# A change to a kernel

A Trainium2 kernel in Tile. Each change is traced through the code before it is run; then its result is given, and at the end why.

## The inputs

From the reference program:

~~~python
kernel_name = 'mk_adj_preln_d2_adj_256_8f8e17'
def setup_inputs(seed: int = 0):
    np.random.seed(seed)
    _w = jnp.asarray
    def _rec_inputs():
        import jax
        import jax.numpy as jnp
        _gk = jax.random.key(seed)
        x = -0.0005207 + 1.001 * jax.random.normal(jax.random.fold_in(_gk, 1), (8, 2048, 256), jnp.float32)
        _w = (1.0 + jnp.arange(2048, dtype=jnp.float32)) ** -0.5
        _w = _w / _w.mean()
        _pij = jnp.clip(0.0078125 * _w[:, None] * _w[None, :], 0.0, 1.0)
        _a = jax.random.uniform(jax.random.fold_in(_gk, 2), (2048, 2048)) < _pij
        adj = _a.astype(jnp.int32)
        return x, adj
    x, adj = _rec_inputs()
    def _L0_gnn_setup():
        import jax, jax.numpy as jnp
        import numpy as np
        import math
        CHUNK = 256
        NUM_HEADS = 4
        EPS = 1e-05
        key = jax.random.key(seed)
        ks = jax.random.split(key, 12)
        B, N, F = (4, 2048, 256)
        x = jax.random.normal(ks[0], (B, N, F), dtype=jnp.float32)
        adj_matrix = jax.random.randint(ks[1], (N, N), 0, 2, dtype=jnp.int32)
        s = 1.0 / math.sqrt(F)
        Wq = jax.random.normal(ks[2], (F, F), dtype=jnp.float32) * s
        bq = jnp.zeros((F,), dtype=jnp.float32)
        Wk = jax.random.normal(ks[3], (F, F), dtype=jnp.float32) * s
        bk = jnp.zeros((F,), dtype=jnp.float32)
        Wv = jax.random.normal(ks[4], (F, F), dtype=jnp.float32) * s
        bv = jnp.zeros((F,), dtype=jnp.float32)
        Wo = jax.random.normal(ks[5], (F, F), dtype=jnp.float32) * s
        bo = jnp.zeros((F,), dtype=jnp.float32)
        gamma = jnp.ones((F,), dtype=jnp.float32)
        beta = jnp.zeros((F,), dtype=jnp.float32)
        return {'x': x, 'adj_matrix': adj_matrix, 'Wq': Wq, 'bq': bq, 'Wk': Wk, 'bk': bk, 'Wv': Wv, 'bv': bv, 'Wo': Wo, 'bo': bo, 'gamma': gamma, 'beta': beta}
    _L0_gnn_all = _L0_gnn_setup()
    _L0_gnn_in = {k: v for k, v in _L0_gnn_all.items() if k in ('Wq', 'bq', 'Wk', 'bk', 'Wv', 'bv', 'Wo', 'bo', 'gamma', 'beta', )}
    del _L0_gnn_all
    def _L1_gnn_setup():
        import jax, jax.numpy as jnp
        import numpy as np
        IN_F = 256
        OUT_F = 256
        ALPHA = 0.01
        NEG_INF = -1000000000.0
        key = jax.random.key(seed)
        k_inp, k_adj, k_W, k_a = jax.random.split(key, 4)
        inp = jax.random.normal(k_inp, (8, 2048, IN_F), dtype=jnp.float32)
        adj = jax.random.randint(k_adj, (2048, 2048), 0, 2, dtype=jnp.int32)
        gain = 1.414
        lim_W = gain * np.sqrt(6.0 / (IN_F + OUT_F))
        W = jax.random.uniform(k_W, (IN_F, OUT_F), minval=-lim_W, maxval=lim_W, dtype=jnp.float32)
        lim_a = gain * np.sqrt(6.0 / (2 * OUT_F + 1))
        a = jax.random.uniform(k_a, (2 * OUT_F, 1), minval=-lim_a, maxval=lim_a, dtype=jnp.float32)
        return {'inp': inp, 'adj': adj, 'W': W, 'a': a}
    _L1_gnn_all = _L1_gnn_setup()
    _L1_gnn_in = {k: v for k, v in _L1_gnn_all.items() if k in ('W', 'a', )}
    del _L1_gnn_all
    return {
        "x": x,
        "adj": adj,
        "L0_gnn_Wq": _L0_gnn_in["Wq"],
        "L0_gnn_bq": _L0_gnn_in["bq"],
        "L0_gnn_Wk": _L0_gnn_in["Wk"],
        "L0_gnn_bk": _L0_gnn_in["bk"],
        "L0_gnn_Wv": _L0_gnn_in["Wv"],
        "L0_gnn_bv": _L0_gnn_in["bv"],
        "L0_gnn_Wo": _L0_gnn_in["Wo"],
        "L0_gnn_bo": _L0_gnn_in["bo"],
        "L0_gnn_gamma": _L0_gnn_in["gamma"],
        "L0_gnn_beta": _L0_gnn_in["beta"],
        "L1_gnn_W": _L1_gnn_in["W"],
        "L1_gnn_a": _L1_gnn_in["a"],
    }
~~~

## The kernel

This version passes the check below.

~~~python
from contextlib import ExitStack
import concourse.bass as bass
import concourse.tile as tile
from concourse import mybir
from concourse.masks import make_identity
from concourse._compat import with_exitstack
F32 = mybir.dt.float32
BF16 = mybir.dt.bfloat16
I32 = mybir.dt.int32
I8 = mybir.dt.int8
AF = mybir.ActivationFunctionType
ALU = mybir.AluOpType
AX = mybir.AxisListType
PSUM = bass.MemoryType.PSUM
P = 128
EPS = 1e-5
HEADS = 4
CHUNK = 256
CLIP = 10.0
SLOPE = 0.01
SHIFT = 30.0
@with_exitstack
def gnn_two_layers(
    ctx: ExitStack,
    tc: tile.TileContext,
    x: bass.AP,
    adj: bass.AP,
    wq: bass.AP,
    bq: bass.AP,
    wk: bass.AP,
    bk: bass.AP,
    wv: bass.AP,
    bv: bass.AP,
    wo: bass.AP,
    bo: bass.AP,
    gamma: bass.AP,
    beta: bass.AP,
    w1: bass.AP,
    a1: bass.AP,
    out: bass.AP,
):
    nc = tc.nc
    B, N, F = x.shape
    FC = F // P
    DH = F // HEADS
    NP = HEADS // 2
    NT = N // P
    NB = 512
    TB = NB // P
    NNB = N // NB
    NCH = N // CHUNK
    KT = CHUNK // P
    SC = float(DH) ** 0.5
    assert F == 256 and DH == 64 and N % NB == 0 and KT == 2
    const = ctx.enter_context(tc.tile_pool(name="const", bufs=1))
    xpool = ctx.enter_context(tc.tile_pool(name="xpool", bufs=2))
    small = ctx.enter_context(tc.tile_pool(name="small", bufs=4))
    ps = ctx.enter_context(tc.tile_pool(name="ps", bufs=2, space=PSUM))
    def ps_s():
        return ps.tile([P, 2, 512], F32, tag="s", name="ps_s")
    def ps_m():
        return ps.tile([P, 512], F32, tag="m", name="ps_m", bufs=4)
    nc.scalar.preload_act_table_set("natural_log_exp_and_others")
    ident = const.tile([P, P], F32, name="ident")
    make_identity(nc, ident)
    ident_b = const.tile([P, P], BF16, name="ident_b")
    nc.vector.tensor_copy(ident_b, ident)
    neghalf = const.tile([P, TB], F32, name="neghalf")
    nc.gpsimd.memset(neghalf, -0.5)
    negshift = const.tile([P, 1], F32, name="negshift")
    nc.gpsimd.memset(negshift, -SHIFT)
    ones = const.tile([P, DH], F32, name="ones")
    nc.gpsimd.memset(ones, 1.0)
    def row_bcast(pool, src, name):
        t = pool.tile([P, F], F32, name=name)
        nc.sync.dma_start(t, bass.AP(tensor=src.tensor, offset=src.offset, ap=[[0, P], [1, F]]))
        return t
    def column(src, name):
        t = const.tile([P, FC], F32, name=name)
        nc.sync.dma_start(t, src.rearrange("(c p) -> p c", p=P))
        return t
    def load_x(b, nb, tag, bufs):
        t = xpool.tile([P, TB, F], F32, tag=tag, name=tag, bufs=bufs)
        nc.sync.dma_start(t, x[b, nb * NB:(nb + 1) * NB, :].rearrange("(t p) f -> p t f", p=P))
        return t
    bq_c = column(bq, "bq_c")
    bk_c = column(bk, "bk_c")
    bv_r = row_bcast(const, bv, "bv_r")
    wqT = const.tile([P, FC, F], F32, name="wqT")
    wkT = const.tile([P, FC, F], F32, name="wkT")
    wvT = const.tile([P, FC, F], F32, name="wvT")
    woT = const.tile([P, FC, F], F32, name="woT")
    w1s = const.tile([P, FC, F + 2], F32, name="w1s")
    bounds = [const.tile([P, NT, NB], I8, name=f"bound{nb}") for nb in range(NNB)]
    lone = const.tile([P, NT], F32, name="lone")
    g = const.tile([P, NT, F + 1], F32, name="g")
    nc.gpsimd.memset(g[:, :, F:F + 1], 1.0)
    with tc.tile_pool(name="setup", bufs=2) as setup:
        for w, wT in ((wq, wqT), (wk, wkT), (wv, wvT), (wo, woT)):
            raw = setup.tile([P, FC, F], F32, tag="raw", name="raw")
            nc.sync.dma_start(raw, w.rearrange("(c p) f -> p c f", p=P))
            pt = ps_m()
            for di in range(FC):
                for do in range(FC):
                    k = di * FC + do
                    nc.tensor.transpose(pt[:, k * P:(k + 1) * P], raw[:, do, di * P:(di + 1) * P], ident)
            nc.vector.tensor_copy(wT.rearrange("p c f -> p (c f)"), pt)
        for t in range(NT):
            rows = setup.tile([P, N], I32, tag="rows", name="rows", bufs=3)
            nc.sync.dma_start(rows, adj[t * P:(t + 1) * P, :])
            z = setup.tile([P, N], BF16, tag="z", name="z")
            nc.vector.tensor_scalar(z, rows, 0.0, None, op0=ALU.is_equal)
            junk = setup.tile([P, N], BF16, tag="junk", name="junk", bufs=1)
            nc.scalar.activation(junk, z, AF.Copy, accum_out=lone[:, t:t + 1])
            dst = bounds[t // TB]
            for half in range(NT // 8):
                pt = ps.tile([P, 8, P], BF16, tag="m", name="ps_z", bufs=4)
                for k in range(8):
                    m = half * 8 + k
                    nc.tensor.transpose(pt[:, k, :], z[:, m * P:(m + 1) * P], ident_b)
                nc.vector.tensor_scalar(
                    dst[:, half * 8:(half + 1) * 8, (t % TB) * P:(t % TB + 1) * P], pt,
                    -2.0 * CLIP * SC, CLIP * SC, op0=ALU.mult, op1=ALU.add,
                )
        nc.vector.tensor_scalar(lone, lone, float(N), None, op0=ALU.is_equal)
        nc.sync.dma_start(w1s[:, :, 0:F], w1.rearrange("(c p) f -> p c f", p=P))
        for i in range(2):
            a_r = row_bcast(setup, a1[i * F:(i + 1) * F, 0], f"a{i}_r")
            for c in range(FC):
                prod = setup.tile([P, F], F32, tag="prod", name="prod")
                nc.vector.scalar_tensor_tensor(
                    prod, w1s[:, c, 0:F], 1.0, a_r, op0=ALU.mult, op1=ALU.mult,
                    accum_out=w1s[:, c, F + i:F + i + 1],
                )
    work = ctx.enter_context(tc.tile_pool(name="work", bufs=2, reuse_waits="tile"))
    bo_r = row_bcast(const, bo, "bo_r")
    gamma_r = row_bcast(const, gamma, "gamma_r")
    beta_r = row_bcast(const, beta, "beta_r")
    def norm_stats(t4, keep=False):
        stats = small.tile([P, TB, 6], F32, tag="stats", name="stats")
        mv = small.tile([P, TB, 2], F32, tag="mv", name="mv")
        for t in range(TB):
            nc.vector.bn_stats(stats[:, t, :], t4[:, t, :])
            nc.vector.bn_aggr(mv[:, t, :], stats[:, t, :])
        ve = small.tile([P, TB], F32, tag="ve", name="ve")
        nc.vector.tensor_scalar_add(ve, mv[:, :, 1], EPS)
        tag, bufs = ("krn", 2 * NNB) if keep else ("rn", 4)
        rn = small.tile([P, 2, TB], F32, tag=tag, name=tag, bufs=bufs)
        nc.gpsimd.tensor_tensor(rn[:, 0, :], ve, neghalf, op=ALU.pow)
        nc.vector.scalar_tensor_tensor(
            rn[:, 1, :], mv[:, :, 0], -1.0, rn[:, 0, :], op0=ALU.mult, op1=ALU.mult
        )
        return mv, rn
    def norm_relu(dst, src, rn, t):
        nc.scalar.activation(dst, src, AF.Relu, bias=rn[:, 1, t:t + 1], scale=rn[:, 0, t:t + 1])
    def normed_transposed(t4, rn, sums=None):
        hT = work.tile([P, FC, NB], F32, tag="hT", name="hT")
        pts = [ps_m() for _ in range(FC)]
        for t in range(TB):
            hn = work.tile([P, F], F32, tag="hn", name="hn", bufs=3)
            norm_relu(hn, t4[:, t, :], rn, t)
            for c in range(FC):
                nc.tensor.transpose(pts[c][:, t * P:(t + 1) * P], hn[:, c * P:(c + 1) * P], ident)
        if sums is None:
            nc.vector.tensor_copy(hT[:, 0, :], pts[0])
            nc.scalar.activation(hT[:, 1, :], pts[1], AF.Copy)
        else:
            for c in range(FC):
                nc.scalar.activation(hT[:, c, :], pts[c], AF.Copy, accum_out=sums[:, c:c + 1])
        return hT
    def project_qkv(hT, nb, q, k, v):
        cols = slice(nb * NB, (nb + 1) * NB)
        for w, b_c, dst in ((wqT, bq_c, q), (wkT, bk_c, k)):
            for do in range(FC):
                pp = ps_m()
                for di in range(FC):
                    nc.tensor.matmul(
                        pp, w[:, di, do * P:(do + 1) * P], hT[:, di, :], start=di == 0, stop=di == FC - 1
                    )
                nc.scalar.activation(dst[do][:, cols], pp, AF.Identity, bias=b_c[:, do:do + 1])
        for t2 in range(TB // 2):
            pp = ps_m()
            for i in range(2):
                t = 2 * t2 + i
                for di in range(FC):
                    nc.tensor.matmul(
                        pp[:, i * F:(i + 1) * F], hT[:, di, t * P:(t + 1) * P], wvT[:, di, :],
                        start=di == 0, stop=di == FC - 1,
                    )
            t0 = nb * TB + 2 * t2
            nc.vector.tensor_tensor(
                v[:, t0:t0 + 2, :], pp.rearrange("p (i f) -> p i f", i=2),
                bv_r[:, None, :].to_broadcast([P, 2, F]), op=ALU.add,
            )
    def logits(q, k, p, nb, mt):
        s = ps_s()
        for i in range(2):
            nc.tensor.matmul(
                s[:, i, :], k[p][i * DH:(i + 1) * DH, mt * P:(mt + 1) * P],
                q[p][i * DH:(i + 1) * DH, nb * NB:(nb + 1) * NB], start=True, stop=True,
            )
        e = work.tile([P, 2, NB], F32, tag="e", name="e", bufs=6)
        nc.vector.scalar_tensor_tensor(
            e, s, -CLIP * SC, bounds[nb][:, mt, :][:, None, :].to_broadcast([P, 2, NB]),
            op0=ALU.max, op1=ALU.min,
        )
        nc.scalar.activation(e, e, AF.Exp, scale=1.0 / SC)
        return e
    def mix(v, es, ctxT, p, j):
        both = work.tile([P, 2, NB], F32, tag="both", name="both")
        nc.gpsimd.tensor_tensor(both, es[0], es[1], op=ALU.add)
        num = ps_m()
        for kt in range(KT):
            for i in range(2):
                h = 2 * p + i
                nc.tensor.matmul(
                    num[i * DH:(i + 1) * DH, :], v[:, j * KT + kt, h * DH:(h + 1) * DH], es[kt][:, i, :],
                    start=kt == 0, stop=kt == KT - 1,
                )
        total = ps_m()
        for i in range(2):
            nc.tensor.matmul(total[i * DH:(i + 1) * DH, :], ones, both[:, i, :], start=True, stop=True)
        rz = work.tile([P, NB], F32, tag="rz", name="rz")
        nc.scalar.activation(rz, total, AF.Ln)
        nc.scalar.activation(rz, rz, AF.Exp, scale=-1.0)
        if j == 0:
            nc.vector.tensor_tensor(ctxT[:, p, :], num, rz, op=ALU.mult)
        else:
            nc.vector.tensor_tensor(rz, num, rz, op=ALU.mult)
            nc.gpsimd.tensor_tensor(ctxT[:, p, :], ctxT[:, p, :], rz, op=ALU.add)
    def finish_layer0(x4, rn0, ctxT):
        o4 = work.tile([P, TB, F], F32, tag="o4", name="o4", bufs=1)
        for t2 in range(TB // 2):
            pp = ps_m()
            for i in range(2):
                t = 2 * t2 + i
                for c in range(FC):
                    nc.tensor.matmul(
                        pp[:, i * F:(i + 1) * F], ctxT[:, c, t * P:(t + 1) * P], woT[:, c, :],
                        start=c == 0, stop=c == FC - 1,
                    )
            nc.vector.tensor_tensor(
                o4[:, 2 * t2:2 * t2 + 2, :], pp.rearrange("p (i f) -> p i f", i=2),
                bo_r[:, None, :].to_broadcast([P, 2, F]), op=ALU.add,
            )
        for t in range(TB):
            hn = work.tile([P, F], F32, tag="hn", name="hn", bufs=3)
            norm_relu(hn, x4[:, t, :], rn0, t)
            nc.gpsimd.tensor_tensor(o4[:, t, :], o4[:, t, :], hn, op=ALU.add)
        mv, rn = norm_stats(o4)
        for t in range(TB):
            o = o4[:, t, :]
            nc.vector.scalar_tensor_tensor(o, o, mv[:, t, 0:1], gamma_r, op0=ALU.subtract, op1=ALU.mult)
            nc.vector.scalar_tensor_tensor(o, o, rn[:, 0, t:t + 1], beta_r, op0=ALU.mult, op1=ALU.add)
        nc.gpsimd.tensor_tensor(x4, x4, o4, op=ALU.add)
    def start_layer1(x4, nb, sd, sums):
        _, rn = norm_stats(x4)
        hT = normed_transposed(x4, rn, sums[:, nb, :])
        for i in range(TB):
            t = nb * TB + i
            pp = ps_m()[:, 0:F + 2]
            for di in range(FC):
                nc.tensor.matmul(
                    pp, hT[:, di, i * P:(i + 1) * P], w1s[:, di, :], start=di == 0, stop=di == FC - 1
                )
            nc.scalar.activation(g[:, t, 0:F], pp[:, 0:F], AF.Copy)
            nc.vector.tensor_copy(sd[:, :, t], pp[:, F:F + 2])
    def layer1(b, xs, sd, sums):
        hsum = small.tile([P, FC], F32, tag="hsum", name="hsum")
        nc.vector.tensor_reduce(hsum, sums.rearrange("p n c -> p c n"), AX.X, ALU.add)
        pm = ps_m()[:, 0:F]
        for c in range(FC):
            nc.tensor.matmul(
                pm, hsum[:, c:c + 1].to_broadcast([P, P]), w1s[:, c, 0:F], start=c == 0, stop=c == FC - 1
            )
        mean = work.tile([P, F], F32, tag="mean", name="mean", bufs=1)
        nc.scalar.activation(mean, pm, AF.Relu, scale=1.0 / N)
        cd = small.tile([P, 2, NT], F32, tag="cd", name="cd", bufs=2)
        nc.scalar.activation(cd[:, 0, :], sd[:, 1, :], AF.Exp)
        nc.scalar.activation(cd[:, 1, :], sd[:, 1, :], AF.Exp, scale=SLOPE, bias=negshift)
        src = work.tile([P, N], F32, tag="src", name="src", bufs=1)
        for c4 in range(NNB):
            pt = ps_m()
            for i in range(TB):
                t = TB * c4 + i
                nc.tensor.transpose(
                    pt[:, i * P:(i + 1) * P], sd[:, 0, t:t + 1].to_broadcast([P, P]), ident
                )
            nc.scalar.activation(
                src[:, c4 * NB:(c4 + 1) * NB], pt, AF.Exp, scale=1.0 - SLOPE, bias=negshift
            )
        for nb in range(NNB):
            if nb % 2 == 0:
                accs = [a[:, i, :] for a in (ps_s(), ps_s()) for i in range(2)]
            else:
                accs = [ps_m() for _ in range(TB)]
            for j2 in range(NT // 2):
                w = work.tile([P, 2, NB], F32, tag="e", name="w", bufs=6)
                for i in range(2):
                    j = 2 * j2 + i
                    nc.vector.tensor_scalar(
                        w[:, i, :], src[:, nb * NB:(nb + 1) * NB], cd[:, 0, j:j + 1], cd[:, 1, j:j + 1],
                        op0=ALU.mult, op1=ALU.max,
                    )
                nc.vector.scalar_tensor_tensor(
                    w, bounds[nb][:, 2 * j2:2 * j2 + 2, :], 0.0, w, op0=ALU.is_gt, op1=ALU.mult
                )
                for i in range(2):
                    j = 2 * j2 + i
                    for t in range(TB):
                        nc.tensor.matmul(
                            accs[t][:, 0:F + 1], w[:, i, t * P:(t + 1) * P], g[:, j, :],
                            start=j == 0, stop=j == NT - 1,
                        )
            x4 = xs[nb]
            for t in range(TB):
                acc = accs[t]
                rz = small.tile([P, 1], F32, tag="rz1", name="rz1")
                nc.vector.tensor_scalar(rz, acc[:, F:F + 1], 1e-37, None, op0=ALU.max)
                nc.vector.reciprocal(rz, rz)
                r = work.tile([P, F], F32, tag="r", name="r", bufs=2)
                nc.scalar.activation(r, acc[:, 0:F], AF.Relu, scale=rz)
                nc.vector.scalar_tensor_tensor(
                    r, mean, lone[:, nb * TB + t:nb * TB + t + 1], r, op0=ALU.mult, op1=ALU.add
                )
                nc.gpsimd.tensor_tensor(x4[:, t, :], x4[:, t, :], r, op=ALU.add)
            nc.sync.dma_start(out[b, nb * NB:(nb + 1) * NB, :].rearrange("(t p) f -> p t f", p=P), x4)
    def project(b):
        q = [work.tile([P, N], F32, tag=f"q{i}", name=f"q{i}", bufs=1) for i in range(NP)]
        k = [work.tile([P, N], F32, tag=f"k{i}", name=f"k{i}", bufs=1) for i in range(NP)]
        v = work.tile([P, NT, F], F32, tag="v", name="v", bufs=1)
        rns = []
        for nb in range(NNB):
            x4 = load_x(b, nb, "xp", 2)
            _, rn = norm_stats(x4, keep=True)
            project_qkv(normed_transposed(x4, rn), nb, q, k, v)
            rns.append(rn)
        return q, k, v, rns
    qkv = project(0)
    for b in range(B):
        q, k, v, rns = qkv
        sd = small.tile([P, 2, NT], F32, tag="sd", name="sd", bufs=2)
        sums = small.tile([P, NNB, FC], F32, tag="sums", name="sums", bufs=2)
        xs = []
        for nb in range(NNB):
            ctxT = work.tile([P, NP, NB], F32, tag="ctx", name="ctxT")
            ahead = None
            for p in range(NP):
                for j in range(NCH):
                    es = [logits(q, k, p, nb, j * KT + kt) for kt in range(KT)]
                    if ahead is not None:
                        mix(v, ahead[2], ctxT, *ahead[:2])
                    ahead = (p, j, es)
            mix(v, ahead[2], ctxT, *ahead[:2])
            xs.append(load_x(b, nb, "x", NNB))
            finish_layer0(xs[nb], rns[nb], ctxT)
            start_layer1(xs[nb], nb, sd, sums)
        if b + 1 < B:
            qkv = project(b + 1)
        layer1(b, xs, sd, sums)
_INS = [
    "x", "adj", "L0_gnn_Wq", "L0_gnn_bq", "L0_gnn_Wk", "L0_gnn_bk", "L0_gnn_Wv", "L0_gnn_bv",
    "L0_gnn_Wo", "L0_gnn_bo", "L0_gnn_gamma", "L0_gnn_beta", "L1_gnn_W", "L1_gnn_a",
]
def kernel(**inputs):
    import numpy as _np
    import concourse.bacc as _bacc
    import concourse.tile as _tile
    from concourse import mybir as _mybir
    from concourse.bass_utils import run_bass_kernel_spmd as _run
    nc = _bacc.Bacc("TRN2", target_bir_lowering=False, num_devices=1)
    arrays, args = {}, []
    for name in _INS:
        a = _np.ascontiguousarray(inputs[name])
        arrays[f"in_{name}_dram"] = a
        args.append(nc.dram_tensor(f"in_{name}_dram", a.shape, _mybir.dt.from_np(a.dtype), kind="ExternalInput").ap())
    shape = tuple(arrays["in_x_dram"].shape)
    args.append(nc.dram_tensor("out_0_dram", shape, F32, kind="ExternalOutput").ap())
    with _tile.TileContext(nc) as tc:
        gnn_two_layers(tc, *args)
    r = _run(nc, [arrays], core_ids=[0])
    return r.results[0]["out_0_dram"]
~~~

## The check

Each version is built for the chip and then run in the instruction-level simulator with its race detector on. The run must end, and the outputs must be finite and agree with the reference within bounds. A version can fail by a data race, a semaphore race, a deadlock, NaN or inf, wrong values, a read of memory that it has not written, or a refusal by the build. The simulator fills memory that was never written with NaN and refuses most reads of bytes that still belong to an earlier tile. Tile gives a tile its slot at its first write; tiles of one tag take their slots in the order in which the code first writes them, while other ready work may be reordered; a deadlock over slots is found when the kernel is built.

## Change 1, to the kernel above

~~~diff
--- before.py
+++ after.py
@@ -136,102 +136,167 @@
     bo_r = row_bcast(const, bo, "bo_r")
     gamma_r = row_bcast(const, gamma, "gamma_r")
     beta_r = row_bcast(const, beta, "beta_r")
-    def norm_stats(t4, keep=False):
-        stats = small.tile([P, TB, 6], F32, tag="stats", name="stats")
-        mv = small.tile([P, TB, 2], F32, tag="mv", name="mv")
-        for t in range(TB):
-            nc.vector.bn_stats(stats[:, t, :], t4[:, t, :])
-            nc.vector.bn_aggr(mv[:, t, :], stats[:, t, :])
+    def norm_stats(t4, mv, tiles):
+        for t in tiles:
+            stats = small.tile([P, 6], F32, tag="stats", name="stats")
+            nc.vector.bn_stats(stats, t4[:, t, :])
+            nc.vector.bn_aggr(mv[:, t, :], stats)
+    def norm_power(mv, rn):
         ve = small.tile([P, TB], F32, tag="ve", name="ve")
         nc.vector.tensor_scalar_add(ve, mv[:, :, 1], EPS)
-        tag, bufs = ("krn", 2 * NNB) if keep else ("rn", 4)
-        rn = small.tile([P, 2, TB], F32, tag=tag, name=tag, bufs=bufs)
         nc.gpsimd.tensor_tensor(rn[:, 0, :], ve, neghalf, op=ALU.pow)
+    def norm_shift(mv, rn):
         nc.vector.scalar_tensor_tensor(
             rn[:, 1, :], mv[:, :, 0], -1.0, rn[:, 0, :], op0=ALU.mult, op1=ALU.mult
         )
+    def norm_tiles(tag, bufs):
+        mv = small.tile([P, TB, 2], F32, tag="mv", name="mv")
+        rn = small.tile([P, 2, TB], F32, tag=tag, name=tag, bufs=bufs)
         return mv, rn
-    def norm_relu(dst, src, rn, t):
-        nc.scalar.activation(dst, src, AF.Relu, bias=rn[:, 1, t:t + 1], scale=rn[:, 0, t:t + 1])
-    def normed_transposed(t4, rn, sums=None):
-        hT = work.tile([P, FC, NB], F32, tag="hT", name="hT")
-        pts = [ps_m() for _ in range(FC)]
+    def normed(t4, rn, t2):
+        hn = work.tile([P, 2, F], F32, tag="hn", name="hn", bufs=3)
+        for i in range(2):
+            t = 2 * t2 + i
+            nc.scalar.activation(
+                hn[:, i, :], t4[:, t, :], AF.Relu, bias=rn[:, 1, t:t + 1], scale=rn[:, 0, t:t + 1]
+            )
+        return hn
+    def transposed(hns, c):
+        pt = ps_m()
         for t in range(TB):
-            hn = work.tile([P, F], F32, tag="hn", name="hn", bufs=3)
-            norm_relu(hn, t4[:, t, :], rn, t)
+            nc.tensor.transpose(pt[:, t * P:(t + 1) * P], hns[t // 2][:, t % 2, c * P:(c + 1) * P], ident)
+        return pt
+    class Projection:
+        def __init__(self, b):
+            self.b = b
+            self.q = self.k = self.v = None
+            self.x, self.mv, self.rn, self.hns, self.hT = {}, {}, {}, {}, {}
+        def load(self, nb):
+            self.x[nb] = load_x(self.b, nb, "xp", 2)
+            self.mv[nb], self.rn[nb] = norm_tiles("krn", 2 * NNB)
+        def stats(self, nb, tiles):
+            norm_stats(self.x[nb], self.mv[nb], tiles)
+            if tiles[-1] == TB - 1:
+                norm_power(self.mv[nb], self.rn[nb])
+        def shift(self, nb):
+            norm_shift(self.mv[nb], self.rn[nb])
+        def norm(self, nb, t2):
+            self.hns.setdefault(nb, []).append(normed(self.x[nb], self.rn[nb], t2))
+        def turn(self, nb, c):
+            if c == 0:
+                self.hT[nb] = work.tile([P, FC, NB], F32, tag="hT", name="hT")
+            pt = transposed(self.hns[nb], c)
+            if c == 0:
+                nc.vector.tensor_copy(self.hT[nb][:, 0, :], pt)
+            else:
+                nc.scalar.activation(self.hT[nb][:, 1, :], pt, AF.Copy)
+        def tiles(self):
+            self.q = [work.tile([P, N], F32, tag=f"q{i}", name=f"q{i}", bufs=1) for i in range(NP)]
+            self.k = [work.tile([P, N], F32, tag=f"k{i}", name=f"k{i}", bufs=1) for i in range(NP)]
+        def qk(self, nb):
+            cols = slice(nb * NB, (nb + 1) * NB)
+            for w, b_c, dst in ((wqT, bq_c, self.q), (wkT, bk_c, self.k)):
+                for do in range(FC):
+                    pp = ps_m()
+                    for di in range(FC):
+                        nc.tensor.matmul(
+                            pp, w[:, di, do * P:(do + 1) * P], self.hT[nb][:, di, :],
+                            start=di == 0, stop=di == FC - 1,
+                        )
+                    nc.scalar.activation(dst[do][:, cols], pp, AF.Identity, bias=b_c[:, do:do + 1])
+        def values(self, nb):
+            if self.v is None:
+                self.v = work.tile([P, NT, F], F32, tag="v", name="v", bufs=1)
+            for t2 in range(TB // 2):
+                pp = ps_m()
+                for i in range(2):
+                    t = 2 * t2 + i
+                    for di in range(FC):
+                        nc.tensor.matmul(
+                            pp[:, i * F:(i + 1) * F], self.hT[nb][:, di, t * P:(t + 1) * P], wvT[:, di, :],
+                            start=di == 0, stop=di == FC - 1,
+                        )
+                t0 = nb * TB + 2 * t2
+                nc.vector.tensor_tensor(
+                    self.v[:, t0:t0 + 2, :], pp.rearrange("p (i f) -> p i f", i=2),
+                    bv_r[:, None, :].to_broadcast([P, 2, F]), op=ALU.add,
+                )
+        def ready(self, nb):
+            self.load(nb)
+            self.stats(nb, range(TB))
+            self.shift(nb)
+            for t2 in range(TB // 2):
+                self.norm(nb, t2)
             for c in range(FC):
-                nc.tensor.transpose(pts[c][:, t * P:(t + 1) * P], hn[:, c * P:(c + 1) * P], ident)
-        if sums is None:
-            nc.vector.tensor_copy(hT[:, 0, :], pts[0])
-            nc.scalar.activation(hT[:, 1, :], pts[1], AF.Copy)
-        else:
-            for c in range(FC):
-                nc.scalar.activation(hT[:, c, :], pts[c], AF.Copy, accum_out=sums[:, c:c + 1])
-        return hT
-    def project_qkv(hT, nb, q, k, v):
-        cols = slice(nb * NB, (nb + 1) * NB)
-        for w, b_c, dst in ((wqT, bq_c, q), (wkT, bk_c, k)):
-            for do in range(FC):
-                pp = ps_m()
-                for di in range(FC):
+                self.turn(nb, c)
+    class Attention:
+        STEPS = [(nb, p, j) for nb in range(NNB) for p in range(NP) for j in range(NCH)]
+        def __init__(self, proj):
+            self.q, self.k, self.v = proj.q, proj.k, proj.v
+            self.es, self.both, self.num, self.rz, self.ctxT = {}, {}, {}, {}, {}
+        def front(self, n):
+            nb, p, j = self.STEPS[n]
+            ss = []
+            for kt in range(KT):
+                mt = j * KT + kt
+                s = ps_s()
+                for i in range(2):
                     nc.tensor.matmul(
-                        pp, w[:, di, do * P:(do + 1) * P], hT[:, di, :], start=di == 0, stop=di == FC - 1
+                        s[:, i, :], self.k[p][i * DH:(i + 1) * DH, mt * P:(mt + 1) * P],
+                        self.q[p][i * DH:(i + 1) * DH, nb * NB:(nb + 1) * NB], start=True, stop=True,
                     )
-                nc.scalar.activation(dst[do][:, cols], pp, AF.Identity, bias=b_c[:, do:do + 1])
-        for t2 in range(TB // 2):
-            pp = ps_m()
+                ss.append(s)
+            es = self.es[n] = []
+            for kt in range(KT):
+                mt = j * KT + kt
+                e = work.tile([P, 2, NB], F32, tag="e", name="e", bufs=6)
+                nc.vector.scalar_tensor_tensor(
+                    e, ss[kt], -CLIP * SC, bounds[nb][:, mt, :][:, None, :].to_broadcast([P, 2, NB]),
+                    op0=ALU.max, op1=ALU.min,
+                )
+                nc.scalar.activation(e, e, AF.Exp, scale=1.0 / SC)
+                es.append(e)
+            both = self.both[n] = work.tile([P, 2, NB], F32, tag="both", name="both")
+            nc.gpsimd.tensor_tensor(both, es[0], es[1], op=ALU.add)
+        def back(self, n):
+            nb, p, j = self.STEPS[n]
+            es, both = self.es.pop(n), self.both.pop(n)
+            num = self.num[n] = ps_m()
+            for kt in range(KT):
+                for i in range(2):
+                    h = 2 * p + i
+                    nc.tensor.matmul(
+                        num[i * DH:(i + 1) * DH, :], self.v[:, j * KT + kt, h * DH:(h + 1) * DH],
+                        es[kt][:, i, :], start=kt == 0, stop=kt == KT - 1,
+                    )
+            total = ps_m()
             for i in range(2):
-                t = 2 * t2 + i
-                for di in range(FC):
-                    nc.tensor.matmul(
-                        pp[:, i * F:(i + 1) * F], hT[:, di, t * P:(t + 1) * P], wvT[:, di, :],
-                        start=di == 0, stop=di == FC - 1,
-                    )
-            t0 = nb * TB + 2 * t2
-            nc.vector.tensor_tensor(
-                v[:, t0:t0 + 2, :], pp.rearrange("p (i f) -> p i f", i=2),
-                bv_r[:, None, :].to_broadcast([P, 2, F]), op=ALU.add,
-            )
-    def logits(q, k, p, nb, mt):
-        s = ps_s()
-        for i in range(2):
-            nc.tensor.matmul(
-                s[:, i, :], k[p][i * DH:(i + 1) * DH, mt * P:(mt + 1) * P],
-                q[p][i * DH:(i + 1) * DH, nb * NB:(nb + 1) * NB], start=True, stop=True,
-            )
-        e = work.tile([P, 2, NB], F32, tag="e", name="e", bufs=6)
-        nc.vector.scalar_tensor_tensor(
-            e, s, -CLIP * SC, bounds[nb][:, mt, :][:, None, :].to_broadcast([P, 2, NB]),
-            op0=ALU.max, op1=ALU.min,
-        )
-        nc.scalar.activation(e, e, AF.Exp, scale=1.0 / SC)
-        return e
-    def mix(v, es, ctxT, p, j):
-        both = work.tile([P, 2, NB], F32, tag="both", name="both")
-        nc.gpsimd.tensor_tensor(both, es[0], es[1], op=ALU.add)
-        num = ps_m()
-        for kt in range(KT):
-            for i in range(2):
-                h = 2 * p + i
-                nc.tensor.matmul(
-                    num[i * DH:(i + 1) * DH, :], v[:, j * KT + kt, h * DH:(h + 1) * DH], es[kt][:, i, :],
-                    start=kt == 0, stop=kt == KT - 1,
-                )
-        total = ps_m()
-        for i in range(2):
-            nc.tensor.matmul(total[i * DH:(i + 1) * DH, :], ones, both[:, i, :], start=True, stop=True)
-        rz = work.tile([P, NB], F32, tag="rz", name="rz")
-        nc.scalar.activation(rz, total, AF.Ln)
-        nc.scalar.activation(rz, rz, AF.Exp, scale=-1.0)
-        if j == 0:
-            nc.vector.tensor_tensor(ctxT[:, p, :], num, rz, op=ALU.mult)
-        else:
-            nc.vector.tensor_tensor(rz, num, rz, op=ALU.mult)
-            nc.gpsimd.tensor_tensor(ctxT[:, p, :], ctxT[:, p, :], rz, op=ALU.add)
-    def finish_layer0(x4, rn0, ctxT):
-        o4 = work.tile([P, TB, F], F32, tag="o4", name="o4", bufs=1)
-        for t2 in range(TB // 2):
-            pp = ps_m()
+                nc.tensor.matmul(total[i * DH:(i + 1) * DH, :], ones, both[:, i, :], start=True, stop=True)
+            rz = self.rz[n] = work.tile([P, NB], F32, tag="rz", name="rz", bufs=3)
+            nc.scalar.activation(rz, total, AF.Ln)
+            nc.scalar.activation(rz, rz, AF.Exp, scale=-1.0)
+        def close(self, n):
+            nb, p, j = self.STEPS[n]
+            num, rz = self.num.pop(n), self.rz.pop(n)
+            if (p, j) == (0, 0):
+                self.ctxT[nb] = work.tile([P, NP, NB], F32, tag="ctx", name="ctxT")
+            dst = self.ctxT[nb][:, p, :]
+            if j == 0:
+                nc.vector.tensor_tensor(dst, num, rz, op=ALU.mult)
+            else:
+                nc.vector.tensor_tensor(rz, num, rz, op=ALU.mult)
+                nc.gpsimd.tensor_tensor(dst, dst, rz, op=ALU.add)
+    class Between:
+        def __init__(self, nb, proj, attention, sd, sums):
+            self.nb, self.proj, self.attention, self.sd, self.sums = nb, proj, attention, sd, sums
+            self.hn0, self.pp, self.hns = {}, {}, []
+        def load(self):
+            self.x4 = load_x(self.proj.b, self.nb, "x", NNB)
+        def residual(self, t2):
+            self.hn0[t2] = normed(self.x4, self.proj.rn[self.nb], t2)
+        def output(self, t2):
+            ctxT = self.attention.ctxT[self.nb]
+            pp = self.pp[t2] = ps_m()
             for i in range(2):
                 t = 2 * t2 + i
                 for c in range(FC):
@@ -239,125 +304,272 @@
                         pp[:, i * F:(i + 1) * F], ctxT[:, c, t * P:(t + 1) * P], woT[:, c, :],
                         start=c == 0, stop=c == FC - 1,
                     )
+        def take(self, t2):
+            if t2 == 0:
+                self.o4 = work.tile([P, TB, F], F32, tag="o4", name="o4", bufs=1)
+                self.mv, self.rn = norm_tiles("rn", 4)
             nc.vector.tensor_tensor(
-                o4[:, 2 * t2:2 * t2 + 2, :], pp.rearrange("p (i f) -> p i f", i=2),
-                bo_r[:, None, :].to_broadcast([P, 2, F]), op=ALU.add,
+                self.o4[:, 2 * t2:2 * t2 + 2, :], self.pp[t2].rearrange("p (i f) -> p i f", i=2),
+                self.hn0[t2], op=ALU.add,
             )
-        for t in range(TB):
-            hn = work.tile([P, F], F32, tag="hn", name="hn", bufs=3)
-            norm_relu(hn, x4[:, t, :], rn0, t)
-            nc.gpsimd.tensor_tensor(o4[:, t, :], o4[:, t, :], hn, op=ALU.add)
-        mv, rn = norm_stats(o4)
-        for t in range(TB):
-            o = o4[:, t, :]
-            nc.vector.scalar_tensor_tensor(o, o, mv[:, t, 0:1], gamma_r, op0=ALU.subtract, op1=ALU.mult)
-            nc.vector.scalar_tensor_tensor(o, o, rn[:, 0, t:t + 1], beta_r, op0=ALU.mult, op1=ALU.add)
-        nc.gpsimd.tensor_tensor(x4, x4, o4, op=ALU.add)
-    def start_layer1(x4, nb, sd, sums):
-        _, rn = norm_stats(x4)
-        hT = normed_transposed(x4, rn, sums[:, nb, :])
-        for i in range(TB):
-            t = nb * TB + i
-            pp = ps_m()[:, 0:F + 2]
+        def bias(self):
+            nc.vector.tensor_tensor(
+                self.o4, self.o4, bo_r[:, None, :].to_broadcast([P, TB, F]), op=ALU.add
+            )
+        def stats(self, tiles):
+            norm_stats(self.o4, self.mv, tiles)
+            if tiles[-1] == TB - 1:
+                norm_power(self.mv, self.rn)
+        def scaled(self, t):
+            o = self.o4[:, t, :]
+            nc.vector.scalar_tensor_tensor(o, o, self.mv[:, t, 0:1], gamma_r, op0=ALU.subtract, op1=ALU.mult)
+            nc.vector.scalar_tensor_tensor(o, o, self.rn[:, 0, t:t + 1], beta_r, op0=ALU.mult, op1=ALU.add)
+        def add(self, t2):
+            two = slice(2 * t2, 2 * t2 + 2)
+            nc.gpsimd.tensor_tensor(self.x4[:, two, :], self.x4[:, two, :], self.o4[:, two, :], op=ALU.add)
+        def stats1(self, tiles):
+            if tiles[0] == 0:
+                self.mv1, self.rn1 = norm_tiles("rn", 4)
+            norm_stats(self.x4, self.mv1, tiles)
+            if tiles[-1] == TB - 1:
+                norm_power(self.mv1, self.rn1)
+        def shift1(self):
+            norm_shift(self.mv1, self.rn1)
+        def norm1(self, t2):
+            self.hns.append(normed(self.x4, self.rn1, t2))
+        def turn1(self, c):
+            self.pt = transposed(self.hns, c)
+        def keep1(self, c):
+            if c == 0:
+                self.hT = work.tile([P, FC, NB], F32, tag="hT", name="hT")
+            nc.scalar.activation(
+                self.hT[:, c, :], self.pt, AF.Copy, accum_out=self.sums[:, self.nb, c:c + 1]
+            )
+        def values(self, t):
+            pp = self.pp[t] = ps_m()
             for di in range(FC):
                 nc.tensor.matmul(
-                    pp, hT[:, di, i * P:(i + 1) * P], w1s[:, di, :], start=di == 0, stop=di == FC - 1
-                )
-            nc.scalar.activation(g[:, t, 0:F], pp[:, 0:F], AF.Copy)
-            nc.vector.tensor_copy(sd[:, :, t], pp[:, F:F + 2])
-    def layer1(b, xs, sd, sums):
-        hsum = small.tile([P, FC], F32, tag="hsum", name="hsum")
-        nc.vector.tensor_reduce(hsum, sums.rearrange("p n c -> p c n"), AX.X, ALU.add)
-        pm = ps_m()[:, 0:F]
-        for c in range(FC):
-            nc.tensor.matmul(
-                pm, hsum[:, c:c + 1].to_broadcast([P, P]), w1s[:, c, 0:F], start=c == 0, stop=c == FC - 1
+                    pp[:, 0:F + 2], self.hT[:, di, t * P:(t + 1) * P], w1s[:, di, :],
+                    start=di == 0, stop=di == FC - 1,
+                )
+        def keep(self, t):
+            pp = self.pp[t]
+            at = self.nb * TB + t
+            nc.scalar.activation(g[:, at, 0:F], pp[:, 0:F], AF.Copy)
+            nc.vector.tensor_copy(self.sd[:, :, at], pp[:, F:F + 2])
+        def beside(self):
+            return {
+                0: [self.load],
+                2: [lambda: self.residual(0), lambda: self.output(0)],
+                3: [lambda: self.take(0), lambda: self.residual(1), lambda: self.output(1)],
+                4: [lambda: self.take(1), self.bias],
+                5: [lambda: self.stats(range(0, 2))],
+                6: [lambda: self.stats(range(2, 4))],
+                7: [lambda: self.scaled(0), lambda: self.scaled(1), lambda: self.add(0)],
+                8: [lambda: self.scaled(2), lambda: self.scaled(3), lambda: self.add(1)],
+                9: [lambda: self.stats1(range(0, 2))],
+                10: [lambda: self.stats1(range(2, 4))],
+                11: [self.shift1, lambda: self.norm1(0), lambda: self.norm1(1)],
+                12: [lambda: self.turn1(0)],
+                13: [lambda: self.keep1(0), lambda: self.turn1(1)],
+                14: [lambda: self.keep1(1), lambda: self.values(0)],
+                15: [lambda: self.keep(0), lambda: self.values(1), lambda: self.values(2)],
+                16: [lambda: self.keep(1), lambda: self.keep(2), lambda: self.values(3)],
+                17: [lambda: self.keep(3)],
+            }
+    class Layer1:
+        def __init__(self, b, xs, sd, sums):
+            self.b, self.xs, self.sd, self.sums = b, xs, sd, sums
+            self.src = {}
+        def mean(self):
+            hsum = small.tile([P, FC], F32, tag="hsum", name="hsum")
+            nc.vector.tensor_reduce(hsum, self.sums.rearrange("p n c -> p c n"), AX.X, ALU.add)
+            pm = ps_m()[:, 0:F]
+            for c in range(FC):
+                nc.tensor.matmul(
+                    pm, hsum[:, c:c + 1].to_broadcast([P, P]), w1s[:, c, 0:F], start=c == 0, stop=c == FC - 1
+                )
+            self.average = work.tile([P, F], F32, tag="mean", name="mean", bufs=1)
+            nc.scalar.activation(self.average, pm, AF.Relu, scale=1.0 / N)
+        def targets(self):
+            self.cd = small.tile([P, 2, NT], F32, tag="cd", name="cd", bufs=2)
+            nc.scalar.activation(self.cd[:, 0, :], self.sd[:, 1, :], AF.Exp)
+            nc.scalar.activation(self.cd[:, 1, :], self.sd[:, 1, :], AF.Exp, scale=SLOPE, bias=negshift)
+        def sources(self, nb):
+            pt = ps_m() if nb < 2 or nb % 2 else ps_s()[:, 0, :]
+            for i in range(TB):
+                t = TB * nb + i
+                nc.tensor.transpose(
+                    pt[:, i * P:(i + 1) * P], self.sd[:, 0, t:t + 1].to_broadcast([P, P]), ident
+                )
+            self.src[nb] = work.tile([P, NB], F32, tag="src", name="src")
+            nc.scalar.activation(self.src[nb], pt, AF.Exp, scale=1.0 - SLOPE, bias=negshift)
+        def weights(self, nb, j2):
+            w = work.tile([P, 2, NB], F32, tag="e", name="w", bufs=6)
+            for i in range(2):
+                j = 2 * j2 + i
+                nc.vector.tensor_scalar(
+                    w[:, i, :], self.src[nb], self.cd[:, 0, j:j + 1], self.cd[:, 1, j:j + 1],
+                    op0=ALU.mult, op1=ALU.max,
+                )
+            nc.vector.scalar_tensor_tensor(
+                w, bounds[nb][:, 2 * j2:2 * j2 + 2, :], 0.0, w, op0=ALU.is_gt, op1=ALU.mult
             )
-        mean = work.tile([P, F], F32, tag="mean", name="mean", bufs=1)
-        nc.scalar.activation(mean, pm, AF.Relu, scale=1.0 / N)
-        cd = small.tile([P, 2, NT], F32, tag="cd", name="cd", bufs=2)
-        nc.scalar.activation(cd[:, 0, :], sd[:, 1, :], AF.Exp)
-        nc.scalar.activation(cd[:, 1, :], sd[:, 1, :], AF.Exp, scale=SLOPE, bias=negshift)
-        src = work.tile([P, N], F32, tag="src", name="src", bufs=1)
-        for c4 in range(NNB):
-            pt = ps_m()
-            for i in range(TB):
-                t = TB * c4 + i
-                nc.tensor.transpose(
-                    pt[:, i * P:(i + 1) * P], sd[:, 0, t:t + 1].to_broadcast([P, P]), ident
-                )
-            nc.scalar.activation(
-                src[:, c4 * NB:(c4 + 1) * NB], pt, AF.Exp, scale=1.0 - SLOPE, bias=negshift
-            )
-        for nb in range(NNB):
+            return w
+        def accumulators(self, nb):
             if nb % 2 == 0:
-                accs = [a[:, i, :] for a in (ps_s(), ps_s()) for i in range(2)]
-            else:
-                accs = [ps_m() for _ in range(TB)]
-            for j2 in range(NT // 2):
-                w = work.tile([P, 2, NB], F32, tag="e", name="w", bufs=6)
-                for i in range(2):
-                    j = 2 * j2 + i
-                    nc.vector.tensor_scalar(
-                        w[:, i, :], src[:, nb * NB:(nb + 1) * NB], cd[:, 0, j:j + 1], cd[:, 1, j:j + 1],
-                        op0=ALU.mult, op1=ALU.max,
+                return [a[:, i, :] for a in (ps_s(), ps_s()) for i in range(2)]
+            return [ps_m() for _ in range(TB)]
+        def products(self, accs, w, j2):
+            for i in range(2):
+                j = 2 * j2 + i
+                for t in range(TB):
+                    nc.tensor.matmul(
+                        accs[t][:, 0:F + 1], w[:, i, t * P:(t + 1) * P], g[:, j, :],
+                        start=j == 0, stop=j == NT - 1,
                     )
-                nc.vector.scalar_tensor_tensor(
-                    w, bounds[nb][:, 2 * j2:2 * j2 + 2, :], 0.0, w, op0=ALU.is_gt, op1=ALU.mult
-                )
-                for i in range(2):
-                    j = 2 * j2 + i
-                    for t in range(TB):
-                        nc.tensor.matmul(
-                            accs[t][:, 0:F + 1], w[:, i, t * P:(t + 1) * P], g[:, j, :],
-                            start=j == 0, stop=j == NT - 1,
-                        )
-            x4 = xs[nb]
+        def finish(self, nb, accs):
+            x4 = self.xs[nb]
             for t in range(TB):
                 acc = accs[t]
                 rz = small.tile([P, 1], F32, tag="rz1", name="rz1")
                 nc.vector.tensor_scalar(rz, acc[:, F:F + 1], 1e-37, None, op0=ALU.max)
                 nc.vector.reciprocal(rz, rz)
-                r = work.tile([P, F], F32, tag="r", name="r", bufs=2)
+                r = work.tile([P, F], F32, tag="r", name="r")
                 nc.scalar.activation(r, acc[:, 0:F], AF.Relu, scale=rz)
                 nc.vector.scalar_tensor_tensor(
-                    r, mean, lone[:, nb * TB + t:nb * TB + t + 1], r, op0=ALU.mult, op1=ALU.add
+                    r, self.average, lone[:, nb * TB + t:nb * TB + t + 1], r, op0=ALU.mult, op1=ALU.add
                 )
                 nc.gpsimd.tensor_tensor(x4[:, t, :], x4[:, t, :], r, op=ALU.add)
-            nc.sync.dma_start(out[b, nb * NB:(nb + 1) * NB, :].rearrange("(t p) f -> p t f", p=P), x4)
-    def project(b):
-        q = [work.tile([P, N], F32, tag=f"q{i}", name=f"q{i}", bufs=1) for i in range(NP)]
-        k = [work.tile([P, N], F32, tag=f"k{i}", name=f"k{i}", bufs=1) for i in range(NP)]
-        v = work.tile([P, NT, F], F32, tag="v", name="v", bufs=1)
-        rns = []
-        for nb in range(NNB):
-            x4 = load_x(b, nb, "xp", 2)
-            _, rn = norm_stats(x4, keep=True)
-            project_qkv(normed_transposed(x4, rn), nb, q, k, v)
-            rns.append(rn)
-        return q, k, v, rns
-    qkv = project(0)
+            nc.sync.dma_start(out[self.b, nb * NB:(nb + 1) * NB, :].rearrange("(t p) f -> p t f", p=P), x4)
+    E = mybir.EngineType
+    ctx.enter_context(tc.manual_schedule(engines={E.PE, E.DVE, E.Activation, E.Pool}))
+    STEPS = len(Attention.STEPS)
+    PER = STEPS // NNB
+    proj = Projection(0)
+    proj.tiles()
+    for nb in range(NNB):
+        proj.ready(nb)
+        proj.qk(nb)
+        proj.values(nb)
+    att = Attention(proj)
+    att.front(0)
     for b in range(B):
-        q, k, v, rns = qkv
         sd = small.tile([P, 2, NT], F32, tag="sd", name="sd", bufs=2)
         sums = small.tile([P, NNB, FC], F32, tag="sums", name="sums", bufs=2)
-        xs = []
-        for nb in range(NNB):
-            ctxT = work.tile([P, NP, NB], F32, tag="ctx", name="ctxT")
-            ahead = None
-            for p in range(NP):
-                for j in range(NCH):
-                    es = [logits(q, k, p, nb, j * KT + kt) for kt in range(KT)]
-                    if ahead is not None:
-                        mix(v, ahead[2], ctxT, *ahead[:2])
-                    ahead = (p, j, es)
-            mix(v, ahead[2], ctxT, *ahead[:2])
-            xs.append(load_x(b, nb, "x", NNB))
-            finish_layer0(xs[nb], rns[nb], ctxT)
-            start_layer1(xs[nb], nb, sd, sums)
-        if b + 1 < B:
-            qkv = project(b + 1)
-        layer1(b, xs, sd, sums)
+        blocks = [Between(nb, proj, att, sd, sums) for nb in range(NNB)]
+        todo = {}
+        for nb in range(NNB - 1):
+            for at, work_ in blocks[nb].beside().items():
+                todo.setdefault((nb + 1) * PER + at, []).extend(work_)
+        last = blocks[NNB - 1]
+        todo.setdefault(STEPS - 4, []).append(last.load)
+        ahead = Projection(b + 1) if b + 1 < B else None
+        if ahead:
+            todo.setdefault(STEPS - 10, []).append(lambda: ahead.load(0))
+            todo.setdefault(STEPS - 8, []).append(lambda: ahead.stats(0, range(0, 2)))
+            todo.setdefault(STEPS - 7, []).append(lambda: ahead.stats(0, range(2, 4)))
+            todo.setdefault(STEPS - 6, []).extend([lambda: ahead.shift(0), lambda: ahead.norm(0, 0)])
+            todo.setdefault(STEPS - 5, []).extend([lambda: ahead.norm(0, 1), lambda: ahead.load(1)])
+            todo.setdefault(STEPS - 4, []).append(lambda: ahead.turn(0, 0))
+            todo.setdefault(STEPS - 3, []).append(lambda: ahead.turn(0, 1))
+            todo.setdefault(STEPS - 2, []).append(lambda: ahead.stats(1, range(0, 2)))
+            todo.setdefault(STEPS - 1, []).append(lambda: ahead.stats(1, range(2, 4)))
+        for n in range(1, STEPS + 1):
+            if n < STEPS:
+                att.front(n)
+            att.back(n - 1)
+            if n >= 2:
+                att.close(n - 2)
+            for do in todo.get(n, ()):
+                do()
+        for n in range(STEPS + 1, STEPS + 3):
+            for do in todo.get(n, ()):
+                do()
+        last.residual(0)
+        last.residual(1)
+        att.close(STEPS - 1)
+        if ahead:
+            ahead.tiles()
+            ahead.qk(0)
+            ahead.shift(1)
+            ahead.norm(1, 0)
+            ahead.norm(1, 1)
+        last.output(0)
+        last.output(1)
+        last.take(0)
+        last.take(1)
+        last.bias()
+        last.stats(range(TB))
+        if ahead:
+            ahead.values(0)
+            ahead.turn(1, 0)
+            ahead.turn(1, 1)
+        for t in range(TB):
+            last.scaled(t)
+            if t % 2:
+                last.add(t // 2)
+        if ahead:
+            ahead.load(2)
+            ahead.qk(1)
+            ahead.stats(2, range(TB))
+            ahead.values(1)
+        last.stats1(range(TB))
+        last.shift1()
+        if ahead:
+            ahead.shift(2)
+            ahead.norm(2, 0)
+            ahead.norm(2, 1)
+            ahead.turn(2, 0)
+            ahead.turn(2, 1)
+            ahead.load(3)
+            ahead.stats(3, range(TB))
+            ahead.qk(2)
+        last.norm1(0)
+        last.norm1(1)
+        if ahead:
+            ahead.values(2)
+        last.turn1(0)
+        last.keep1(0)
+        last.turn1(1)
+        last.keep1(1)
+        if ahead:
+            ahead.shift(3)
+            ahead.norm(3, 0)
+            ahead.norm(3, 1)
+            ahead.turn(3, 0)
+            ahead.turn(3, 1)
+        for t in range(TB):
+            last.values(t)
+            last.keep(t)
+        one = Layer1(b, [blk.x4 for blk in blocks], sd, sums)
+        if ahead:
+            ahead.qk(3)
+        one.targets()
+        one.sources(0)
+        one.sources(1)
+        if ahead:
+            ahead.values(3)
+        one.mean()
+        pieces = [(nb, j2) for nb in range(NNB) for j2 in range(NT // 2)]
+        ws, accs, done = {}, {}, None
+        for i in range(2):
+            ws[i] = one.weights(*pieces[i])
+        for i, (nb, j2) in enumerate(pieces):
+            if i + 2 < len(pieces):
+                ws[i + 2] = one.weights(*pieces[i + 2])
+            if j2 == 0:
+                accs[nb] = one.accumulators(nb)
+            if j2 == 2 and nb + 1 < NNB and nb + 1 not in one.src:
+                one.sources(nb + 1)
+            one.products(accs[nb], ws.pop(i), j2)
+            if j2 == 1 and nb > 0:
+                one.finish(nb - 1, accs.pop(nb - 1))
+            if ahead and i == len(pieces) - 3:
+                proj = ahead
+                att = Attention(proj)
+                att.front(0)
+        one.finish(NNB - 1, accs.pop(NNB - 1))
 _INS = [
     "x", "adj", "L0_gnn_Wq", "L0_gnn_bq", "L0_gnn_Wk", "L0_gnn_bk", "L0_gnn_Wv", "L0_gnn_bv",
     "L0_gnn_Wo", "L0_gnn_bo", "L0_gnn_gamma", "L0_gnn_beta", "L1_gnn_W", "L1_gnn_a",
~~~

### Trace

1. The diff in order.
- `norm_stats` is split into `norm_stats`, `norm_power`, `norm_shift` and `norm_tiles`. The "stats" tile shrinks to [P,6].
- `normed` writes [P,2,F] tiles, tag "hn", bufs=3. `transposed` takes one "m" bank and reads both hn pairs.
- `Projection` cuts q/k/v work into pieces (tags "xp", "krn", "hn", "hT", "m", "q0", "q1", "k0", "k1" and "v" among them).
- `Attention` has `front`, `back` and `close` (tags "s", "e", "both", "m", "rz" with bufs 3, "ctx").
- `Between` carries the layer-0 end and layer-1 start, placed by `beside` (tags "hn", "o4", "mv", "rn", "hT", "m").
- `Layer1` uses "src" as two [P,NB] tiles, plus "e", "s" and "m".
- The driver adds `tc.manual_schedule` over PE, DVE, Activation and Pool, and interleaves the next batch's projection.

2. Space, since the total is large. Bytes per partition, padded to 32:
- const: 512+256+32+32+256+64+1024+8192+2080+32768+64+16448+3072 = 64800.
- xpool: 4×4096 + 2×4096 = 24576.
- work: hT 8192, hn 6144, q 16384, k 16384, v 16384, e 24576, both 8192, rz 6144, ctx 8192, o4 4096, mean 1024, src 4096, r 2048 = 121856.
- small: stats 128, mv 128, ve 128, rn 128, krn 256, hsum 128, cd 256, rz1 128, sd 256, sums 64 = 1600.

The sum is 212832. The Trainium skill (SBUF page) puts usable space at about 208 KiB, so it only just fits. PSUM is "s" 2×2 banks plus "m" 4 banks, 8 in all.

3. Operand legality. `take` reads PSUM `pp` and SBUF `hn0`, so it has one PSUM input. `close` reads `num` from PSUM and `rz` from SBUF. Pool operations read only SBUF, such as `ve`, `es`, `o4`, `x4`, `rz`. `total` uses fp32 `ones` and `both`. Nothing here is refused.

4. Constants. NNB = 2048/512 = 4, NP = 2 and NCH = 2048/256 = 8. So `STEPS` = 4·2·8 = 64 and `PER` = 16. Block nb's work sits at (nb+1)·16 + at. Block 0 covers 16..33, block 1 covers 32..49, and block 2 covers 48..65.

5. Attention pipeline, first trips. n=1: `front(1)`, `back(0)` take num0 and total0. n=2: `front(2)`, `back(1)` take num1 and total1, then `close(0)`. Live "m" tiles peak at num0, num1 and total1, which is 3 of 4. "e" has two per front with two fronts live, 4 of 6. "both" has two live, and "rz" has at most three. These close.

6. Does "m" run out when `beside` adds banks? At offset 15, `values(1)` and `values(2)` leave pp1 and pp2 live beside num(n-1). At offset 16, `back` takes num(n) as the fourth, and total(n) finds none free. It waits for `close(n-1)` on DVE, which reads num(n-1) and rz(n-1). Ahead of it on DVE stand the front's operations, fed by matmuls that precede total(n) on PE, or, at n=64, which has no front, `ahead.stats(1, range(2, 4))`, which needs nothing from PE. DVE therefore advances and frees the bank. This is a stall and no cycle.

7. "hn" in a middle block, block 0. n=18: `residual(0)`. n=19: `take(0)` then `residual(1)`. n=20: `take(1)`. n=27: `norm1(0)` and `norm1(1)`, two tiles, last read by `turn1(1)` at n=29. At most 2 of 3 slots are in use. Blocks 0 and 1 close.

8. Does "hn" still fit where block 2 meets `ahead`? For b=0, `ahead` exists, since B=8. The entries are:
- 58 = STEPS-6: `ahead.shift(0)`, `ahead.norm(0, 0)`.
- 59: block 2 offset 11 comes first, `shift1`, `norm1(0)`, `norm1(1)`. Then STEPS-5 gives `ahead.norm(0, 1)` and `ahead.load(1)`.
- 60: block 2 offset 12, `turn1(0)`; then `last.load`, then `ahead.turn(0, 0)`.
- 61: block 2 offset 13, `keep1(0)`, `turn1(1)`; then `ahead.turn(0, 1)`.

The list order holds because `beside()` entries are put into `todo` before the `ahead` ones.

9. Slots by hand. Block 2's residual tiles are finished at n=52. At 58 tile A (ahead 0,0) takes one slot. At 59 tiles B and C (norm1 0 and 1) take the other two. `ahead.norm(0, 1)` then needs tile D, a fourth with `bufs=3`. D's first write is an ACTIVATE.

10. Who frees a slot for D? `transposed` reads `hns[t // 2][:, t % 2, c * P:...]` for every t, so each c reads both tiles of a pair. A is last read by `ahead.turn(0, 1)` at 61. B and C are last read by `turn1(1)` at 61. All three releases are PE transposes at 61.

11. Can PE reach `turn1(1)` with D unwritten? At n=60, PE has `ahead.turn(0, 0)` before it, whose transposes for t=2 and t=3 read D. `manual_schedule(engines={E.PE, ...})` puts PE and Activation in written order, so PE stops there until ACT writes D. ACT stops at D until PE reaches 61. The cycle is ACT `ahead.norm(0, 1)` → slot release by PE `turn1(1)` → PE `ahead.turn(0, 0)` → D.

12. Is there a second block even earlier? At n=60, `front(60)` needs its exps on ACT, queued after D. The matmuls of `back(59)` at 60 need es(59) and both(59), and the exps of es(59) precede D on ACT. `close(58)` is likewise ready. `front(61)` and `back(60)` stand behind the blocked PE work, and `back(60)` itself would need exps queued behind D on ACT. Unlike step 6, the releasing instruction lies behind one that needs the waiting tile, so no other engine can break it.

13. Could a different slot choice help? All three tiles have unfinished readers, so free-pool or rotating choice gives the same result. ACT order is also fixed: A at 58, B and C before D at 59.

14. Remaining places. In the tail, `last.residual(0)` and `residual(1)` come before `ahead.norm(1, 0)` and `norm(1, 1)`, again four hn tiles, while `last.take(0)` follows both. `norm(1, 1)` on ACT waits for `take(0)` on DVE, which needs `last.output(0)` on PE. On PE, `ahead.qk(0)` precedes it, and its "m" banks are drained by ACT activations placed before `norm(1, 1)`. `output(0)` itself needs ctxT, produced by `close(STEPS - 1)`, which is before it. That one resolves. "xp" with 2 buffers: `load(2)` follows both norms of block 0, so it closes. Layer 1's `accumulators` alternate "s" and "m", and `finish(nb-1)` comes at j2=1. `sources(nb+1)` comes at j2=2, after those banks are read.

15. Weighing. Values, legality and space show no fault, though space is tight. The hn cycle at n=59..61 of batch 0 follows from written order alone, on every schedule that keeps PE and ACT in order. Tile looks for slot deadlocks while building, so the forecast is a deadlock reported at build time.

Verdict before the run: it deadlocks (chance of passing: 5 in 100).

### Result

The version deadlocked.

~~~text
DeadlockException: Deadlock detected!
Tile x_4267 (needed by I-4268, InstDMACopy from kernel.py::84) is waiting for a slot of tag 'x' (without tag= or offset=, a tile's tag is its name) of pool 'xpool' (bufs=4); all of that tag's slots are held by x_1294, x_1829, x_2366, x_2799.
Tile xp_3053 (needed by I-3054, InstDMACopy from kernel.py::84) is waiting for a slot of tag 'xp' (without tag= or offset=, a tile's tag is its name) of pool 'xpool' (bufs=2); all of that tag's slots are held by xp_2569, xp_2763.
Tile hn_2760 (needed by I-2761, InstActivation from kernel.py::160) is waiting for a slot of tag 'hn' (without tag= or offset=, a tile's tag is its name) of pool 'work' (bufs=3); all of that tag's slots are held by hn_2723, hn_2754, hn_2757.
If the tiles on a line above must be live at the same time, raise bufs= for their tag or give some of them another tag.
  line 591, in kernel: with _tile.TileContext(nc) as tc:
~~~

## Trying a fix

Steps 9 to 11 found it: hn_2760 is tile D, and hn_2723, hn_2754 and hn_2757 are A, B and C, filling bufs=3. A fourth buffer exceeds step 2's room; D and `ahead.turn(0, 0)` must follow `turn1(1)`.

~~~diff
--- before.py
+++ after.py
@@ -471,6 +471,6 @@
             todo.setdefault(STEPS - 7, []).append(lambda: ahead.stats(0, range(2, 4)))
             todo.setdefault(STEPS - 6, []).extend([lambda: ahead.shift(0), lambda: ahead.norm(0, 0)])
-            todo.setdefault(STEPS - 5, []).extend([lambda: ahead.norm(0, 1), lambda: ahead.load(1)])
-            todo.setdefault(STEPS - 4, []).append(lambda: ahead.turn(0, 0))
+            todo.setdefault(STEPS - 5, []).append(lambda: ahead.load(1))
+            todo.setdefault(STEPS - 3, []).extend([lambda: ahead.norm(0, 1), lambda: ahead.turn(0, 0)])
             todo.setdefault(STEPS - 3, []).append(lambda: ahead.turn(0, 1))
             todo.setdefault(STEPS - 2, []).append(lambda: ahead.stats(1, range(0, 2)))
~~~

At n=61 `turn1(1)` now stands before D on PE, so B and C are released and D gets a slot; only A, B and C are live before. The risk is the "m" tag: both ahead turns meet num(60), total(60) and the pt of `turn1(1)`, five tiles for four banks. Ln, earlier on ACT, releases total(60), so this is a wait, not a cycle. SBUF stays as tight as in step 2; a hidden fault in the long tail remains possible. Chance of passing: 83 in 100.

The patched version passed the check.

The patch cures the fault: the deadlock is gone and the check passes, though the patched version was not run on a chip. The pass confirms the order around n=61; it does not show how long the "m" wait lasts. `ahead.norm(0, 1)` is written two steps later and `ahead.turn(0, 0)` one. By the same count, both ahead norms and turns could precede `norm1(0)`; that is untried, but by that count "must follow" in the try is too strict. D itself is written on ACT; on PE, `turn1(1)` now stands before `ahead.turn(0, 0)`, which reads D.

## Why change 1 failed

A slot frees when the last access to its tile, here a read, has run. When every slot of the tag is held, at least one of those readers must not stand, on an engine kept in written order, behind work that needs the waiting tile. A's last reader still stands so in the patched version; those of B and C no longer do. That order under `manual_schedule` is inferred from its name and the runs. Before the change, each [P,F] "hn" tile of `normed_transposed` was transposed for both `c` at once, with no manual order. The "xp" and "x" waits are likely consequences.

On a chip. The build stops while the instructions are being ordered, so no program exists and nothing reaches a chip.

The trace in hindsight. The forecast was right. Steps 8 to 11 decided it, and they hold.

Recounted: 64800+24576+121856+1600 = 212832 against about 208 KiB, and the patched version keeps these tiles. The stall of step 6 is no cycle in the patched version, which keeps offsets 15 and 16 for blocks 0, 1 and 2. The tail of step 14 stands there too, and ran.

Step 11 rested on a reading of `manual_schedule`, whose body is not printed.

To carry over. When hand-ordered work of two chains shares one tag, list the live tiles at each step where the chains overlap. Where they exceed the slots, check that at least one instruction that frees a slot does not depend, through the order of its engine or through other engines, on work that needs the tile still waiting or that stands behind its first write.
